# A change to a kernel

A Trainium2 kernel in Tile for eight cores. Each change is traced through the code before it is run; then its result is given, and at the end why.

## The inputs

From the reference program:

~~~python
kernel_name = 'mk_seq_postln_d1_jaxref_r4_69a562'
_drawn_inputs = setup_float32
def setup_float32(seed: int=0):
    np.random.seed(seed)
    _w = jnp.asarray
    def _L0_attn_setup():
        import jax, jax.numpy as jnp
        import numpy as np
        B, L, D = (2, 512, 256)
        H, HD = (16, 64)
        LD = 64
        key = jax.random.key(0)
        ks = jax.random.split(key, 6)
        s = lambda fan_in: 1.0 / np.sqrt(fan_in)
        x_bld = jax.random.normal(ks[0], (B, L, D), dtype=jnp.float32)
        Wq = jax.random.normal(ks[1], (D, H, HD), dtype=jnp.float32) * s(D)
        Wkv_down = jax.random.normal(ks[2], (D, LD), dtype=jnp.float32) * s(D)
        Wk_up = jax.random.normal(ks[3], (LD, H, HD), dtype=jnp.float32) * s(LD)
        Wv_up = jax.random.normal(ks[4], (LD, H, HD), dtype=jnp.float32) * s(LD)
        Wout = jax.random.normal(ks[5], (H, HD, D), dtype=jnp.float32) * s(H * HD)
        return {'x_bld': x_bld, 'Wq': Wq, 'Wkv_down': Wkv_down, 'Wk_up': Wk_up, 'Wv_up': Wv_up, 'Wout': Wout}
    _L0_attn_in = _L0_attn_setup()
    def _L0_ffn_setup():
        import math
        import jax, jax.numpy as jnp
        import numpy as np
        CAPACITY_FACTOR = 1.25
        key = jax.random.key(0)
        ks = jax.random.split(key, 5)
        B, S, H, F, E = (4, 1024, 256, 256, 32)
        scale_in = 1.0 / math.sqrt(H)
        scale_mid = 1.0 / math.sqrt(F)
        return {'x': jax.random.normal(ks[0], (B, S, H), dtype=jnp.float32), 'w_router': jax.random.normal(ks[1], (H, E), dtype=jnp.float32) * scale_in, 'w_gate': jax.random.normal(ks[2], (E, H, F), dtype=jnp.float32) * scale_in, 'w_up': jax.random.normal(ks[3], (E, H, F), dtype=jnp.float32) * scale_in, 'w_down': jax.random.normal(ks[4], (E, F, H), dtype=jnp.float32) * scale_mid}
    _L0_ffn_in = _L0_ffn_setup()
    _d = {'L0_attn_x_bld': _L0_attn_in['x_bld'], 'L0_attn_Wq': _L0_attn_in['Wq'], 'L0_attn_Wkv_down': _L0_attn_in['Wkv_down'], 'L0_attn_Wk_up': _L0_attn_in['Wk_up'], 'L0_attn_Wv_up': _L0_attn_in['Wv_up'], 'L0_attn_Wout': _L0_attn_in['Wout'], 'L0_ffn_w_router': _L0_ffn_in['w_router'], 'L0_ffn_w_gate': _L0_ffn_in['w_gate'], 'L0_ffn_w_up': _L0_ffn_in['w_up'], 'L0_ffn_w_down': _L0_ffn_in['w_down']}
    _x0 = _d['L0_attn_x_bld']
    _d['L0_attn_x_bld'] = jax.random.normal(jax.random.fold_in(jax.random.key(0), 1), (8, 1024, 256), dtype=_x0.dtype)
    del _x0
    return _d
def setup_float32(seed=0):
    import zlib
    import numpy as np
    out = dict(_drawn_inputs(seed))
    spreads = {}
    factors = {}
    for name, (base, spread) in spreads.items():
        noise = np.random.default_rng([zlib.crc32(name.encode()), seed]).standard_normal(out[name].shape)
        drawn = base * np.exp(spread * noise) if base else spread * noise
        out[name] = jnp.asarray(drawn.astype(out[name].dtype))
    for name, factor in factors.items():
        out[name] = (out[name] * factor).astype(out[name].dtype)
    return out
def setup_inputs():
    return {k: jnp.asarray(v).astype(jnp.bfloat16) for k, v in setup_float32(0).items()}
~~~

## The kernel

This version passes the check below.

~~~python
from collections import deque
import numpy as np
import concourse.bass as bass
import concourse.tile as tile
from concourse.libnrt import get_dma_mask_from_physical, logical_to_physical_core_id
from concourse.replica_groups import CoreAddress
from concourse import mybir
BF = mybir.dt.bfloat16
F16 = mybir.dt.float16
F32 = mybir.dt.float32
I32 = mybir.dt.int32
U32 = mybir.dt.uint32
ACT = mybir.ActivationFunctionType
ALU = mybir.AluOpType
AX = mybir.AxisListType
L, D, H, LD, E, F = 1024, 256, 16, 64, 32, 256
NP = H // 2
CAP = 320
S = 32
NJ = E * S // 128
EPS = 1e-5
GROUPS = [(0, 3), (3, 3), (6, 2)]
ALLC = [list(range(8))]
def input_shard_spec():
    return {"L0_attn_x_bld": (("core_a", "core_b", "hbm"), None, None)}
def kernel(tc, ins, outs):
    nc = tc.nc
    x = ins["L0_attn_x_bld"]
    Wq, Wkvd, Wku, Wvu, Wo = (ins["L0_attn_" + n] for n in ("Wq", "Wkv_down", "Wk_up", "Wv_up", "Wout"))
    Wr, Wg, Wu, Wd = (ins["L0_ffn_w_" + n] for n in ("router", "gate", "up", "down"))
    out = outs[0]
    with (
        tc.sbuf_pool(name="const", bufs=1) as cp,
        tc.sbuf_pool(name="work", bufs=2) as wp,
        tc.sbuf_pool(name="pp", bufs=10) as pp,
        tc.tile_pool(name="dram", bufs=1, space=bass.MemoryType.DRAM) as dp,
        tc.tile_pool(name="ps_s", bufs=5, space=bass.MemoryType.PSUM) as ps_s,
        tc.tile_pool(name="ps_y", bufs=1, space=bass.MemoryType.PSUM) as ps_y,
        tc.tile_pool(name="ps_m", bufs=2, space=bass.MemoryType.PSUM) as ps_m,
    ):
        xv = x[0].rearrange("(t p) d -> p t d", p=128)
        xt = [cp.tile([128, n, D], BF, name=f"xt{g}") for g, (_, n) in enumerate(GROUPS)]
        wqv = Wq.rearrange("(k p) h e -> p k (h e)", p=128)
        wqa = cp.tile([128, 2, 128], BF, name="wqa")
        wqb = cp.tile([128, 2, 384], BF, name="wqb")
        wqc = cp.tile([128, 2, 512], BF, name="wqc")
        wku = cp.tile([64, H * LD], BF, name="wku")
        wkv1 = cp.tile([128, 2, 64], BF, name="wkv1")
        wvu = cp.tile([64, H * LD], BF, name="wvu")
        wo = cp.tile([128, NP, D], BF, name="wo", tag="r")
        wr = cp.tile([128, 2, E], BF, name="wr")
        nc.sync.dma_start(xt[0][:], xv[:, 0:3, :])
        nc.scalar.dma_start(wqa[:], wqv[:, :, 0:128])
        nc.scalar.dma_start(wku[:], Wku.rearrange("c h e -> c (h e)"))
        nc.sync.dma_start(wkv1[:], Wkvd.rearrange("(k p) c -> p k c", p=128))
        nc.sync.dma_start(xt[1][:], xv[:, 3:6, :])
        nc.scalar.dma_start(wqb[:], wqv[:, :, 128:512])
        nc.sync.dma_start(xt[2][:], xv[:, 6:8, :])
        nc.sync.dma_start(wqc[:], wqv[:, :, 512:1024])
        nc.sync.dma_start(wvu[:], Wvu.rearrange("c h e -> c (h e)"))
        nc.sync.dma_start(wo[:], Wo.rearrange("(a b) e o -> (b e) a o", b=2))
        nc.sync.dma_start(wr[:], Wr.rearrange("(k p) e -> p k e", p=128))
        def wqs(p, k):
            if p == 0:
                return wqa[:, k, :]
            if p < 4:
                return wqb[:, k, (p - 1) * 128 : p * 128]
            return wqc[:, k, (p - 4) * 128 : (p - 3) * 128]
        ident = cp.tile([128, 128], BF, name="ident")
        nc.gpsimd.memset(ident[:], 0.0)
        nc.gpsimd.affine_select(ident[:], ident[:], [[-1, 128]], ALU.not_equal, 1.0, base=0, channel_multiplier=1)
        bd = cp.tile([128, NP, 128], BF, name="bd", tag="bd")
        nc.gpsimd.memset(bd[:], 0.0)
        wvT = cp.tile([128, NP, 128], BF, name="wvT")
        nc.gpsimd.memset(wvT[:], 0.0)
        tri = cp.tile([128, 128], BF, name="tri")
        nc.gpsimd.memset(tri[:], 1.0)
        nc.gpsimd.affine_select(tri[:], tri[:], [[1, 128]], ALU.is_gt, 0.0, base=0, channel_multiplier=-1)
        ones = cp.tile([128, 128], BF, name="ones")
        nc.gpsimd.memset(ones[:], 1.0)
        iot = cp.tile([128, E * S], F16, name="iot")
        nc.gpsimd.iota(iot[:], [[1, E * S]], base=0, channel_multiplier=0, allow_small_or_imprecise_dtypes=True)
        iof = cp.tile([128, E], F32, name="iof")
        nc.gpsimd.iota(iof[:], [[1, E]], base=0, channel_multiplier=0, allow_small_or_imprecise_dtypes=True)
        one0 = cp.tile([16, 128], F32, name="one0")
        nc.gpsimd.memset(one0[:], 0.0)
        nc.gpsimd.memset(one0[0:1, :], 1.0)
        zt = cp.tile([128, 1, D], BF, name="zt")
        nc.gpsimd.memset(zt[:], 0.0)
        wgu = cp.tile([128, E, 2, 2 * F], BF, name="wgu")
        wd = cp.tile([128, E, 2, D], BF, name="wd")
        xs = [dp.tile([E * S, D], BF, name=f"xs{g}") for g in range(2)]
        ys = [dp.tile([E * S, D], BF, name=f"ys{g}") for g in range(2)]
        for c in range(0, E, 4):
            nc.sync.dma_start(wgu[:, c : c + 4, :, 0:F], Wg[c : c + 4].rearrange("e (k p) f -> p e k f", p=128))
            nc.sync.dma_start(wgu[:, c : c + 4, :, F : 2 * F], Wu[c : c + 4].rearrange("e (k p) f -> p e k f", p=128))
            nc.sync.dma_start(wd[:, c : c + 4], Wd[c : c + 4].rearrange("e (k p) f -> p e k f", p=128))
            if c in (4, 8):
                nc.sync.dma_start(xs[c // 4 - 1][:].rearrange("(a p) d -> p a d", p=128), zt[:].broadcast_to([128, NJ, D]))
        pid = nc.sync.partition_id()
        below = nc.inline_tensor(np.tril(np.ones((8, 8), np.float32), -1), name="below_tab")
        rmask = cp.tile([16, 8], F32, name="rmask")
        nc.sync.dma_start(rmask[:], below[bass.ds(pid, 1), :].broadcast_to([16, 8]))
        load = {"a": 0.0, "v": 0.0}
        def vcopy(o, i):
            nc.vector.tensor_copy(o, i)
        def acopy(o, i):
            nc.scalar.activation(o, i, ACT.Copy)
        def evac(o, i):
            cols = int(np.prod(i.shape[1:]))
            a, v = cols / 1.2 + 51, cols / 0.96 + 65
            if load["a"] + a < load["v"] + v:
                load["a"] += a
                acopy(o, i)
            else:
                load["v"] += v
                vcopy(o, i)
        wkvd = cp.tile([128, 2, 128], BF, name="wkvd")
        xT = [cp.tile([128, 2, n * 128], BF, name=f"xT{g}") for g, (_, n) in enumerate(GROUPS)]
        latT = [cp.tile([128, n * 128], BF, name=f"latT{g}") for g, (_, n) in enumerate(GROUPS)]
        lat = [cp.tile([128, n, LD + 1], BF, name=f"lat{g}") for g, (_, n) in enumerate(GROUPS)]
        tile_of = {}
        for g, (t0, n) in enumerate(GROUPS):
            for t in range(n):
                tile_of[t0 + t] = (g, t)
        def prep_x(g, cpy):
            n = GROUPS[g][1]
            pt = ps_m.tile([128, 2, n * 128], BF, name="pxt", tag="m")
            for t in range(n):
                for k in range(2):
                    nc.tensor.transpose(pt[:, k, t * 128 : t * 128 + 128], xt[g][:, t, k * 128 : k * 128 + 128], ident[:])
            cpy(xT[g][:], pt[:])
        def prep_lat(g, cpy):
            n = GROUPS[g][1]
            pl = ps_m.tile([128, n * 128], F32, name="pl", tag="m")
            for k in range(2):
                nc.tensor.matmul(pl[:], wkvd[:, k, :], xT[g][:, k, :], start=k == 0, stop=k == 1)
            cpy(latT[g][:], pl[:])
            nc.vector.memset(lat[g][:, :, LD : LD + 1], 1.0)
            pn = ps_m.tile([128, n, LD], F32, name="pn", tag="m")
            for t in range(n):
                for k in range(2):
                    nc.tensor.matmul(pn[:, t, :], xT[g][:, k, t * 128 : t * 128 + 128], wkvd[:, k, 0:LD], start=k == 0, stop=k == 1)
            vcopy(lat[g][:, :, 0:LD], pn[:])
        wqT = cp.tile([128, NP, 256], BF, name="wqT", tag="wqT")
        wqf = [cp.tile([128, 2, 128], BF, name=f"wqf{p}") for p in range(NP)]
        def blockdiag(dst, src):
            pv = ps_m.tile([128, NP, 64], BF, name="pv", tag="m")
            for p in range(NP):
                nc.tensor.transpose(pv[:, p, :], src[:, p * 128 : p * 128 + 128], ident[0:64, 0:64])
            vcopy(dst[0:64, :, 0:64], pv[0:64])
            vcopy(dst[64:128, :, 64:128], pv[64:128])
        def fold_t(p0, p1, cpy):
            pq = ps_m.tile([128, p1 - p0, 256], BF, name="pq", tag="m")
            for p in range(p0, p1):
                for k in range(2):
                    nc.tensor.transpose(pq[:, p - p0, k * 128 : k * 128 + 128], wqs(p, k), ident[:])
            cpy(wqT[:, p0:p1, :], pq[:])
        def fold_q(p, cpy):
            pw = ps_m.tile([128, 2, 128], F32, name="pw", tag="m")
            for k in range(2):
                nc.tensor.matmul(pw[:, k, :], wqT[:, p, k * 128 : k * 128 + 128], bd[:, p, :], start=True, stop=True)
            cpy(wqf[p][:], pw[:])
        w2 = cp.tile([128, NP, D], BF, name="w2")
        def fold_out(p):
            pw = ps_m.tile([128, 2, D], F32, name="pw2", tag="m")
            for j in range(2):
                nc.tensor.matmul(pw[:, j, :], wvT[:, p + j, :], wo[:, p + j, :], start=True, stop=True)
            vcopy(w2[:, p : p + 2, :], pw[:])
        qTs = {}
        def proj(g, p):
            W = GROUPS[g][1] * 128
            pq = ps_m.tile([128, W], F32, name="pqp", tag="m")
            for k in range(2):
                nc.tensor.matmul(pq[:], wqf[p][:, k, :], xT[g][:, k, :], start=k == 0, stop=k == 1)
            qT = wp.tile([128, W], BF, name="qT", tag="qT", bufs=4)
            evac(qT[:], pq[:])
            qTs[g, p] = qT
        yns = [cp.tile([128, n, H * LD], BF, name=f"yn{g}", tag=f"yn{g % 2}") for g, (_, n) in enumerate(GROUPS)]
        rcs = cp.tile([128, len(GROUPS), NP, 6], F32, name="rcs")
        pys = {}
        def score(batch):
            tiles = []
            for segs in batch:
                ss = [ps_s.tile([128, 512], F32, name="s", tag="s") for _ in range(2)]
                for g, p, kt, q0, nq, o in segs:
                    kg, kk = tile_of[kt]
                    for h in range(2):
                        nc.tensor.matmul(
                            ss[h][:, o * 128 : (o + nq) * 128],
                            latT[kg][64 * h : 64 * h + 64, kk * 128 : kk * 128 + 128],
                            qTs[g, p][64 * h : 64 * h + 64, q0 * 128 : (q0 + nq) * 128],
                            start=True,
                            stop=True,
                        )
                tiles.append(ss)
            res = []
            for segs, ss in zip(batch, tiles):
                w = (segs[-1][5] + segs[-1][4]) * 128
                pts = []
                for h in range(2):
                    pt = pp.tile([128, 512], BF, name="pt", tag="p")
                    load["a"] += w / 1.2 + 51
                    nc.scalar.activation(pt[:, 0:w], ss[h][:, 0:w], ACT.Exp, scale=0.125)
                    dg = [o for g, p, kt, q0, nq, o in segs if kt == GROUPS[g][0] + q0]
                    while dg:
                        m = 1
                        while m < len(dg) and dg[m] == dg[0] + m:
                            m += 1
                        v = pt[:, dg[0] * 128 : (dg[0] + m) * 128].rearrange("p (m q) -> p m q", m=m)
                        nc.gpsimd.affine_select(v, v, [[0, m], [1, 128]], ALU.is_ge, 0.0, base=0, channel_multiplier=-1)
                        dg = dg[m:]
                    pts.append(pt)
                res.append((segs, pts))
            return res
        def pv_parts(batch):
            parts = []
            for segs, pts in batch:
                for sg in segs:
                    if not parts or parts[-1][0] != sg[:2]:
                        parts.append((sg[:2], []))
                    parts[-1][1].append((sg, pts))
            return parts
        def pv(part):
            (g, p), items = part
            t0, n = GROUPS[g]
            first = (g, p) not in pys
            if first:
                pys[g, p] = ps_y.tile([128, n, 2, LD + 1], F32, name="py", tag="y")
            py = pys[g, p]
            for (_, _, kt, q0, nq, o), pts in items:
                kg, kk = tile_of[kt]
                for h in range(2):
                    for qt in range(q0, q0 + nq):
                        nc.tensor.matmul(
                            py[:, qt, h, :],
                            pts[h][:, (o + qt - q0) * 128 : (o + qt - q0 + 1) * 128],
                            lat[kg][:, kk, :],
                            start=first,
                            stop=kt == max(0, t0 + qt - 1),
                            skip_group_check=True,
                        )
                        first = False
            sg = items[-1][0]
            if (g, p, sg[2], sg[3] + sg[4] - 1) in lastb:
                rc = rcs[:, g, p, 0 : 2 * n].rearrange("p (q h o) -> p q h o", h=2, o=1)
                nc.vector.reciprocal(rc, py[:, :, :, LD : LD + 1])
                nc.vector.tensor_tensor(
                    yns[g][:, :, p * 128 : p * 128 + 128].rearrange("p q (h c) -> p q h c", h=2),
                    py[:, :, :, 0:LD],
                    rc.broadcast_to([128, n, 2, LD]),
                    ALU.mult,
                )
                load["v"] += 102 + n * 128 / 0.96 + 70
                return p == NP - 1
            return False
        def rsqrt(var, n, tag):
            ve = wp.tile([128, n], F32, name="ve", tag=tag + "ve")
            nc.vector.tensor_scalar(ve[:], var, EPS, None, ALU.add)
            ti = wp.tile([128, n], I32, name="ti", tag=tag + "ti")
            nc.vector.tensor_scalar(ti[:], ve[:].bitcast(I32), 1, None, ALU.arith_shift_right)
            y = wp.tile([128, n], F32, name="y", tag=tag + "y")
            nc.vector.tensor_scalar(y[:].bitcast(I32), ti[:], -1.0, float(0x5F3759DF), ALU.mult, ALU.add)
            for _ in range(2):
                a = wp.tile([128, n], F32, name="a", tag=tag + "a")
                nc.vector.tensor_tensor(a[:], y[:], y[:], ALU.mult)
                nc.vector.scalar_tensor_tensor(a[:], a[:], -0.5, ve[:], ALU.mult, ALU.mult)
                y2 = wp.tile([128, n], F32, name="y2", tag=tag + "y")
                nc.vector.scalar_tensor_tensor(y2[:], a[:], 1.5, y[:], ALU.add, ALU.mult)
                y = y2
            return y
        def layernorm(r, n, o, tag):
            st = wp.tile([128, n, 6], F32, name="st", tag=tag + "st")
            mv = wp.tile([128, n, 2], F32, name="mv", tag=tag + "mv")
            for t in range(n):
                nc.vector.bn_stats(st[:, t, :], r[:, t, :])
                nc.vector.bn_aggr(mv[:, t, :], st[:, t, :])
            rs = rsqrt(mv[:, :, 1], n, tag)
            for t in range(n):
                nc.vector.tensor_scalar(o[:, t, :], r[:, t, :], mv[:, t, 0:1], rs[:, t : t + 1], ALU.subtract, ALU.mult)
        st_ = {}
        state = {"hold": 0, "tail": False}
        def post(g, tail):
            t0, n = GROUPS[g]
            c1 = acopy if tail else evac
            r = cp.tile([128, n, D], F32, name=f"r{g}", tag="r")
            for t in range(n):
                pyt = ps_m.tile([128, NP, 128], BF, name="pyt", tag="m")
                for p in range(NP):
                    nc.tensor.transpose(pyt[:, p, :], yns[g][:, t, p * 128 : p * 128 + 128], ident[:])
                yT = wp.tile([128, NP, 128], BF, name="yT", tag="yT")
                c1(yT[:], pyt[:])
                yield 520
                po = ps_m.tile([128, D], F32, name="po", tag="m")
                for p in range(NP):
                    nc.tensor.matmul(po[:], yT[:, p, :], w2[:, p, :], start=p == 0, stop=p == NP - 1)
                nc.vector.tensor_tensor(r[:, t, :], po[:], xt[g][:, t, :], ALU.add)
                yield 1050
            x1 = cp.tile([128, n, D], BF, name=f"x1{g}")
            layernorm(r, n, x1, "l1")
            yield -4
            x1T = cp.tile([128, 2, n * 128], BF, name=f"x1T{g}", tag="x1T")
            px = ps_m.tile([128, 2, n * 128], BF, name="px", tag="m")
            for t in range(n):
                for k in range(2):
                    nc.tensor.transpose(px[:, k, t * 128 : t * 128 + 128], x1[:, t, k * 128 : k * 128 + 128], ident[:])
            c1(x1T[:], px[:])
            yield 390
            pl = ps_m.tile([128, n, E], F32, name="plg", tag="m")
            for t in range(n):
                for k in range(2):
                    nc.tensor.matmul(pl[:, t, :], x1T[:, k, t * 128 : t * 128 + 128], wr[:, k, :], start=k == 0, stop=k == 1)
            lg = wp.tile([128, n, E], F32, name="lg", tag="lg")
            vcopy(lg[:], pl[:])
            mx = wp.tile([128, n, 8], F32, name="mx", tag="mx")
            ix = wp.tile([128, n, 8], U32, name="ix", tag="ix")
            for t in range(n):
                nc.vector.max(mx[:, t, :], lg[:, t, :])
                nc.vector.max_index(ix[:, t, :], mx[:, t, :], lg[:, t, :])
            ixf = wp.tile([128, n, 1], F32, name="ixf", tag="ixf")
            vcopy(ixf[:], ix[:, :, 0:1])
            oh = cp.tile([128, n, E], BF, name=f"oh{g}")
            nc.vector.tensor_tensor(
                oh[:], iof[:].unsqueeze(1).broadcast_to([128, n, E]), ixf[:].broadcast_to([128, n, E]), ALU.is_equal
            )
            yield -3
            pr = ps_m.tile([128, n + 1, E], F32, name="pr", tag="m")
            for t in range(n):
                for u in range(t):
                    nc.tensor.matmul(pr[:, t, :], ones[:], oh[:, u, :], start=u == 0, stop=False)
                nc.tensor.matmul(pr[:, t, :], tri[:], oh[:, t, :], start=t == 0, stop=True)
            for t in range(n):
                nc.tensor.matmul(pr[:, n, :], ones[:], oh[:, t, :], start=t == 0, stop=t == n - 1)
            cnt = cp.tile([128, E], F32, name=f"cnt{g}")
            vcopy(cnt[:], pr[:, n, :])
            tmp = wp.tile([128, n, E], F32, name="tmp", tag="tmp")
            nc.vector.tensor_tensor(tmp[:], pr[:, 0:n, :], oh[:], ALU.mult)
            rk = cp.tile([128, n, 1], F32, name=f"rk{g}")
            nc.vector.tensor_reduce(rk[:], tmp[:], AX.X, ALU.add)
            big = wp.tile([128, n, 1], F32, name="big", tag="big")
            nc.vector.tensor_scalar(big[:], rk[:], float(S), 1.0e6, ALU.is_ge, ALU.mult)
            nc.vector.tensor_tensor(big[:], big[:], rk[:], ALU.add)
            slf = cp.tile([128, n, 1], F32, name=f"slf{g}")
            nc.vector.scalar_tensor_tensor(slf[:], ixf[:], float(S), big[:], ALU.mult, ALU.add)
            lm = wp.tile([128, n, E], F32, name="lm", tag="lm")
            nc.vector.tensor_tensor(lm[:], lg[:], mx[:, :, 0:1].broadcast_to([128, n, E]), ALU.subtract)
            le = wp.tile([128, n, E], F32, name="le", tag="le")
            nc.scalar.activation(le[:], lm[:], ACT.Exp)
            st_[g] = dict(x1=x1, oh=oh, cnt=cnt, rk=rk, slf=slf, le=le)
        def gate(g):
            n = GROUPS[g][1]
            gs = wp.tile([128, n, 1], F32, name="gs", tag="gs")
            nc.vector.tensor_reduce(gs[:], st_[g]["le"][:], AX.X, ALU.add)
            gt = cp.tile([128, n, 1], F32, name=f"gt{g}")
            nc.vector.reciprocal(gt[:], gs[:])
            st_[g]["gt"] = gt
        def ffn(xsT, yl):
            def up(j):
                if state["tail"]:
                    pg = ps_s.tile([128, 512], F32, name="pg", tag="s")
                else:
                    pg = ps_m.tile([128, 512], F32, name="pg", tag="m")
                for k in range(2):
                    for i in range(4):
                        nc.tensor.matmul(
                            pg[32 * i : 32 * i + 32, :],
                            xsT[:, k, j * 128 + i * S : j * 128 + (i + 1) * S],
                            wgu[:, 4 * j + i, k, :],
                            start=k == 0,
                            stop=k == 1,
                            skip_group_check=True,
                            tile_position=(0, 32 * i),
                        )
                th = wp.tile([128, F], BF, name="th", tag="th")
                load["a"] += 270
                load["v"] += 670
                nc.scalar.activation(th[:], pg[:, 0:F], ACT.Tanh, scale=0.5)
                sg = wp.tile([128, F], BF, name="sg", tag="sg")
                nc.vector.scalar_tensor_tensor(sg[:], th[:], 1.0, pg[:, 0:F], ALU.add, ALU.mult)
                h = wp.tile([128, F], BF, name="h", tag="h", bufs=4)
                nc.vector.scalar_tensor_tensor(h[:], sg[:], 0.5, pg[:, F : 2 * F], ALU.mult, ALU.mult)
                return h
            def tr(j, h):
                ph = ps_m.tile([128, 2, 128], BF, name="ph", tag="m")
                for f in range(2):
                    nc.tensor.transpose(ph[:, f, :], h[:, f * 128 : f * 128 + 128], ident[:])
                hT = wp.tile([128, 2, 128], BF, name="hT", tag="hT", bufs=3)
                (acopy if state["tail"] else evac)(hT[:], ph[:])
                return hT
            def down(j, hT):
                pd = ps_m.tile([128, D], F32, name="pd", tag="m")
                for f in range(2):
                    for i in range(4):
                        nc.tensor.matmul(
                            pd[32 * i : 32 * i + 32, :],
                            hT[:, f, i * S : i * S + S],
                            wd[:, 4 * j + i, f, :],
                            start=f == 0,
                            stop=f == 1,
                            skip_group_check=True,
                            tile_position=(0, 32 * i),
                        )
                (evac if not state["tail"] else acopy if j % 2 else vcopy)(yl[:, j, :], pd[:])
            hs, hTs = {}, {}
            for j in range(NJ + 4):
                if j < NJ:
                    hs[j] = up(j)
                if 0 <= j - 4 < NJ:
                    down(j - 4, hTs.pop(j - 4))
                yield 900
                if 0 <= j - 2 < NJ:
                    hTs[j - 2] = tr(j - 2, hs.pop(j - 2))
                    yield 150
        def moe_dma(g):
            n = GROUPS[g][1]
            x1, slf = st_[g]["x1"], st_[g]["slf"]
            sl = cp.tile([128, n], U32, name=f"sl{g}")
            vcopy(sl[:], slf[:, :, 0])
            gate(g)
            yield -1
            prev = []
            for t in range(n):
                sc = nc.gpsimd.indirect_dma_start(
                    out=xs[g][:],
                    out_offset=bass.IndirectOffsetOnAxis(ap=sl[:, t : t + 1], axis=0),
                    in_=x1[:, t, :],
                    in_offset=None,
                    bounds_check=E * S - 1,
                    oob_is_err=False,
                )
                for a in prev:
                    tc.declare_no_dep(sc.ins, a.ins, reason="distinct rows")
                prev.append(sc)
                yield -1
            xsl = cp.tile([128, NJ, D], BF, name=f"xsl{g}", tag="xsl")
            ld = nc.sync.dma_start(xsl[:], xs[g][:].rearrange("(a p) d -> p a d", p=128))
            for a in prev:
                tc.add_manual_dep(
                    ld.ins, a.ins.name, mybir.DependencyInfo(mybir.DependencyClass.Sync, mybir.DependencyReason.DATA), reason="scattered rows"
                )
            yield -6
            xsT = cp.tile([128, 2, E * S], BF, name=f"xsT{g}", tag="xsT")
            for a in range(0, NJ, 4):
                pz = ps_m.tile([128, 2, 512], BF, name="pz", tag="m")
                for i in range(4):
                    for k in range(2):
                        nc.tensor.transpose(pz[:, k, i * 128 : i * 128 + 128], xsl[:, a + i, k * 128 : k * 128 + 128], ident[:])
                evac(xsT[:, :, a * 128 : a * 128 + 512], pz[:])
                yield 520
            yl = cp.tile([128, NJ, D], BF, name=f"yl{g}", tag="yl")
            yield from ffn(xsT, yl)
            nc.sync.dma_start(ys[g][:].rearrange("(a p) d -> p a d", p=128), yl[:])
            og = cp.tile([128, n, D], BF, name=f"og{g}")
            nc.vector.memset(og[:], 0.0)
            yield -6
            for t in range(n):
                nc.gpsimd.indirect_dma_start(
                    out=og[:, t, :],
                    out_offset=None,
                    in_=ys[g][:],
                    in_offset=bass.IndirectOffsetOnAxis(ap=sl[:, t : t + 1], axis=0),
                    bounds_check=E * S - 1,
                    oob_is_err=False,
                )
            st_[g]["og"] = [og[:, t, :] for t in range(n)]
        def moe_pe(g):
            n = GROUPS[g][1]
            x1, slf = st_[g]["x1"], st_[g]["slf"]
            P = cp.tile([128, n, E * S], BF, name="P", tag="wqT")
            for t in range(n):
                nc.vector.tensor_scalar(P[:, t, :], iot[:], slf[:, t, :], None, ALU.is_equal)
            xsT = cp.tile([128, 2, E * S], BF, name="xsTp", tag="xsT")
            for c in range(2):
                for k in range(2):
                    px = ps_s.tile([128, 512], F32, name="pxs", tag="s")
                    for t in range(n):
                        nc.tensor.matmul(
                            px[:], x1[:, t, k * 128 : k * 128 + 128], P[:, t, c * 512 : c * 512 + 512], start=t == 0, stop=t == n - 1
                        )
                    (vcopy, acopy)[k](xsT[:, k, c * 512 : c * 512 + 512], px[:])
            PT = cp.tile([128, NJ, n * 128], BF, name="PT", tag="bd")
            for c in range(0, NJ, 4):
                pz = ps_m.tile([128, 4, n * 128], BF, name="pzt", tag="m")
                for j in range(4):
                    for t in range(n):
                        nc.tensor.transpose(pz[:, j, t * 128 : t * 128 + 128], P[:, t, (c + j) * 128 : (c + j + 1) * 128], ident[:])
                (vcopy, acopy)[c // 4](PT[:, c : c + 4, :], pz[:])
            yl = cp.tile([128, NJ, D], BF, name="ylp", tag="yl")
            for _ in ffn(xsT, yl):
                pass
            gate(g)
            po = ps_m.tile([128, n, D], F32, name="pog", tag="m")
            for t in range(n):
                for j in range(NJ):
                    nc.tensor.matmul(
                        po[:, t, :], PT[:, j, t * 128 : t * 128 + 128], yl[:, j, :], start=j == 0, stop=j == NJ - 1, skip_group_check=True
                    )
            st_[g]["og"] = [po[:, t, :] for t in range(n)]
        prep_x(0, vcopy)
        vcopy(wkvd[:, :, 0:64], wkv1[:])
        vcopy(wkvd[:, :, 64:128], wkv1[:])
        blockdiag(bd, wku)
        fold_t(0, 1, acopy)
        prep_lat(0, acopy)
        fold_q(0, vcopy)
        fold_t(1, 4, acopy)
        proj(0, 0)
        fold_q(1, vcopy)
        def setup():
            prep_x(1, evac)
            yield 400
            prep_lat(1, evac)
            yield 600
            prep_x(2, evac)
            yield 300
            prep_lat(2, evac)
            yield 400
            blockdiag(wvT, wvu)
            yield 300
            for p in range(0, NP, 2):
                fold_out(p)
                yield 280
        blocks, lastb = [], set()
        for g, (t0, n) in enumerate(GROUPS):
            for p in range(NP):
                blocks += [(g, p, t0 + q, q) for q in range(n)]
                blocks += [(g, p, kt, q) for kt in range(t0 + n) for q in range(max(0, kt - t0 + 1), n)]
                lastb.add(blocks[-1])
        t0s = [t0 for t0, _ in GROUPS]
        steps = []
        for i in range(0, len(blocks), 4):
            segs = []
            for o, (g, p, kt, q) in enumerate(blocks[i : i + 4]):
                if segs and segs[-1][:3] == (g, p, kt) and segs[-1][3] + segs[-1][4] == q and kt != t0s[g] + segs[-1][3]:
                    segs[-1] = segs[-1][:4] + (segs[-1][4] + 1, segs[-1][5])
                else:
                    segs.append((g, p, kt, q, 1, o))
            steps.append(segs)
        order = [(g, p) for g in range(len(GROUPS)) for p in range(NP)]
        need = {}
        for i, segs in enumerate(steps):
            for sg in segs:
                need.setdefault(sg[:2], i // 2)
        bg = deque([setup()])
        def run_bg():
            if state["hold"] > 0:
                state["hold"] -= 1
                return
            while bg:
                try:
                    c = next(bg[0])
                except StopIteration:
                    bg.popleft()
                    continue
                if c < 0:
                    state["hold"] = -c
                return
        done = []
        nproj, nfold = 2, 2
        proj(0, 1)
        ordered = tc.manual_schedule(engines={mybir.EngineType.PE, mybir.EngineType.Activation})
        ordered.__enter__()
        for b in range(len(steps) // 2 + 1):
            batch = steps[2 * b : 2 * b + 2]
            lo = max(0, 2 * b - 3)
            hi = max(0, 2 * b - 1) if batch else len(steps)
            parts = deque(pv_parts(done[lo:hi]))
            jobs = []
            while nfold < NP and need[order[nfold]] <= b + 2:
                jobs.append((fold_q, (nfold, evac)))
                nfold += 1
            if b == 0:
                jobs.append((fold_t, (4, 8, evac)))
            while nproj < len(order) and need[order[nproj]] <= b + 1:
                jobs.append((proj, order[nproj]))
                nproj += 1
            nfill = max(0, 3 - len(jobs))
            def do_part():
                part = parts.popleft()
                if pv(part) and part[0][0] < 2:
                    bg.append(post(part[0][0], False))
                    bg.append(moe_dma(part[0][0]))
            def do_job():
                nonlocal nfill
                if jobs:
                    f, a = jobs.pop(0)
                    f(*a)
                elif nfill:
                    nfill -= 1
                    run_bg()
            if len(parts) > 1:
                do_part()
            if batch:
                done += score(batch)
            do_job()
            while parts:
                do_part()
                do_job()
            while jobs or nfill:
                do_job()
        ordered.__exit__(None, None, None)
        state["tail"] = True
        while 1 not in st_:
            for _ in bg.popleft():
                pass
        for _ in post(2, True):
            pass
        fos = []
        def accept(g, thr):
            n = GROUPS[g][1]
            d = st_[g]
            tmp = wp.tile([128, n, E], F32, name="tmp2", tag="tmp")
            nc.vector.tensor_tensor(tmp[:], d["oh"][:], thr[:].unsqueeze(1).broadcast_to([128, n, E]), ALU.mult)
            th = wp.tile([128, n, 1], F32, name="tht", tag="tht")
            nc.vector.tensor_reduce(th[:], tmp[:], AX.X, ALU.add)
            ac = cp.tile([128, n, 1], F32, name=f"ac{g}")
            nc.vector.tensor_tensor(ac[:], d["rk"][:], th[:], ALU.is_lt)
            nc.vector.tensor_tensor(ac[:], ac[:], d["gt"][:], ALU.mult)
            nc.vector.tensor_tensor(d["x1"][:], d["x1"][:], d["x1"][:], ALU.add)
            d["ac"] = ac
        def finalize(g):
            t0, n = GROUPS[g]
            d = st_[g]
            r2 = cp.tile([128, n, D], F32, name="r2", tag="r")
            for t in range(n):
                nc.vector.scalar_tensor_tensor(r2[:, t, :], d["og"][t], d["ac"][:, t, :], d["x1"][:, t, :], ALU.mult, ALU.add)
            fo = cp.tile([128, n, D], BF, name=f"fo{g}", tag=("xsl", "yn1", "yn0")[g])
            layernorm(r2, n, fo, "l2")
            nc.sync.dma_start(out[0].rearrange("(t p) d -> p t d", p=128)[:, t0 : t0 + n, :], fo[:])
            fos.append(fo)
        def send(cc):
            for arm in tc.SwitchCoreId([mybir.EngineType.Pool, mybir.EngineType.SP], n=128):
                me = arm.logical % 8
                phys = [logical_to_physical_core_id(arm.logical - me + r, arm.node_id_4) for r in range(8)]
                masks = [get_dma_mask_from_physical(phys[r], phys[0]) for r in range(8)]
                dst = CoreAddress.from_physical(phys[0])
                if me == 0:
                    cc.wait_entry_barrier(synchronizes=[])
                for g, (t0, n) in enumerate(GROUPS):
                    if me == 0:
                        cc.wait_inc(cc.sems[g], sum(m.bit_count() for m in masks[1:]), acquire=[allos[g][:]])
                        for r in range(1, 8):
                            nc.sync.dma_start(
                                out[r].rearrange("(t p) d -> p t d", p=128)[:, t0 : t0 + n, :],
                                allos[g][r].rearrange("p (t d) -> p t d", t=n),
                            )
                    else:
                        cc.remote_dma(
                            allos[g][me],
                            fos[g][:].rearrange("p t d -> p (t d)"),
                            remote_sem=cc.sems[g],
                            pid=dst.pnc,
                            routing_id=dst.rid,
                            dma_engine_mask=masks[me],
                        )
        mine = cp.tile([16, E], F32, name="mine")
        nc.vector.tensor_tensor(mine[:], st_[0]["cnt"][0:16, :], st_[1]["cnt"][0:16, :], ALU.add)
        nc.vector.tensor_tensor(mine[:], mine[:], st_[2]["cnt"][0:16, :], ALU.add)
        every = cp.tile([16, 8, E], F32, name="every")
        allos = [dp.tile([8, 128, n * D], BF, name=f"allo{g}") for g, (_, n) in enumerate(GROUPS)]
        with tc.collective(replica_groups=ALLC, shared_outs=[every[:]] + [a[:] for a in allos], sems=4) as cc:
            inc = cc.remote_dma_broadcast_einops(every[:], mine[:], remote_sem=cc.sems[3], repeat="R p f -> S p R f")
            cc.wait_inc(cc.sems[3], inc, acquire=[every[:]])
            for b in bg:
                for _ in b:
                    pass
            ev = wp.tile([16, 8, E], F32, name="ev", tag="ev")
            nc.vector.tensor_tensor(ev[:], every[:], rmask[:].unsqueeze(2).broadcast_to([16, 8, E]), ALU.mult)
            off = wp.tile([16, E], F32, name="off", tag="off")
            nc.vector.tensor_reduce(off[:], ev[:].rearrange("p r e -> p e r"), AX.X, ALU.add)
            po = ps_m.tile([128, E], F32, name="pof", tag="m")
            nc.tensor.matmul(po[:], one0[:], off[:], start=True, stop=True)
            thr = [cp.tile([128, E], F32, name=f"thr{g}") for g in range(3)]
            nc.vector.tensor_scalar(thr[0][:], po[:], -1.0, float(CAP), ALU.mult, ALU.add)
            for g in range(2):
                nc.vector.tensor_tensor(thr[g + 1][:], thr[g][:], st_[g]["cnt"][:], ALU.subtract)
                accept(g, thr[g])
                finalize(g)
            moe_pe(2)
            accept(2, thr[2])
            finalize(2)
            send(cc)
~~~

## The check

Each version is built for the chip and then run in the instruction-level simulator with its race detector on. The run must end, and the outputs must be finite and agree with the reference within bounds. A version can fail by a data race, a semaphore race, a deadlock, NaN or inf, wrong values, a read of memory that it has not written, or a refusal by the build. The simulator fills memory that was never written with NaN and refuses most reads of bytes that still belong to an earlier tile. Tile gives a tile its slot at its first write; tiles of one tag take their slots in the order in which the code first writes them, while other ready work may be reordered; a deadlock over slots is found when the kernel is built.

## Change 1, to the kernel above

~~~diff
--- before.py
+++ after.py
@@ -244,13 +244,14 @@
             sg = items[-1][0]
             if (g, p, sg[2], sg[3] + sg[4] - 1) in lastb:
                 rc = rcs[:, g, p, 0 : 2 * n].rearrange("p (q h o) -> p q h o", h=2, o=1)
-                nc.vector.reciprocal(rc, py[:, :, :, LD : LD + 1])
-                nc.vector.tensor_tensor(
-                    yns[g][:, :, p * 128 : p * 128 + 128].rearrange("p q (h c) -> p q h c", h=2),
-                    py[:, :, :, 0:LD],
-                    rc.broadcast_to([128, n, 2, LD]),
-                    ALU.mult,
-                )
+                with tc.high_priority():
+                    nc.vector.reciprocal(rc, py[:, :, :, LD : LD + 1])
+                    nc.vector.tensor_tensor(
+                        yns[g][:, :, p * 128 : p * 128 + 128].rearrange("p q (h c) -> p q h c", h=2),
+                        py[:, :, :, 0:LD],
+                        rc.broadcast_to([128, n, 2, LD]),
+                        ALU.mult,
+                    )
                 load["v"] += 102 + n * 128 / 0.96 + 70
                 return p == NP - 1
             return False
@@ -354,7 +355,7 @@
             gt = cp.tile([128, n, 1], F32, name=f"gt{g}")
             nc.vector.reciprocal(gt[:], gs[:])
             st_[g]["gt"] = gt
-        def ffn(xsT, yl):
+        def ffn(xsT, yl, silu=False):
             def up(j):
                 if state["tail"]:
                     pg = ps_s.tile([128, 512], F32, name="pg", tag="s")
@@ -371,14 +372,18 @@
                             skip_group_check=True,
                             tile_position=(0, 32 * i),
                         )
-                th = wp.tile([128, F], BF, name="th", tag="th")
                 load["a"] += 270
                 load["v"] += 670
-                nc.scalar.activation(th[:], pg[:, 0:F], ACT.Tanh, scale=0.5)
-                sg = wp.tile([128, F], BF, name="sg", tag="sg")
-                nc.vector.scalar_tensor_tensor(sg[:], th[:], 1.0, pg[:, 0:F], ALU.add, ALU.mult)
+                th = wp.tile([128, F], BF, name="th", tag="th")
                 h = wp.tile([128, F], BF, name="h", tag="h", bufs=4)
-                nc.vector.scalar_tensor_tensor(h[:], sg[:], 0.5, pg[:, F : 2 * F], ALU.mult, ALU.mult)
+                if silu:
+                    nc.scalar.activation(th[:], pg[:, 0:F], ACT.Silu)
+                    nc.vector.tensor_tensor(h[:], th[:], pg[:, F : 2 * F], ALU.mult)
+                else:
+                    nc.scalar.activation(th[:], pg[:, 0:F], ACT.Tanh, scale=0.5)
+                    sg = wp.tile([128, F], BF, name="sg", tag="sg")
+                    nc.vector.scalar_tensor_tensor(sg[:], th[:], 1.0, pg[:, 0:F], ALU.add, ALU.mult)
+                    nc.vector.scalar_tensor_tensor(h[:], sg[:], 0.5, pg[:, F : 2 * F], ALU.mult, ALU.mult)
                 return h
             def tr(j, h):
                 ph = ps_m.tile([128, 2, 128], BF, name="ph", tag="m")
@@ -486,7 +491,7 @@
                         nc.tensor.transpose(pz[:, j, t * 128 : t * 128 + 128], P[:, t, (c + j) * 128 : (c + j + 1) * 128], ident[:])
                 (vcopy, acopy)[c // 4](PT[:, c : c + 4, :], pz[:])
             yl = cp.tile([128, NJ, D], BF, name="ylp", tag="yl")
-            for _ in ffn(xsT, yl):
+            for _ in ffn(xsT, yl, True):
                 pass
             gate(g)
             po = ps_m.tile([128, n, D], F32, name="pog", tag="m")
@@ -578,7 +583,7 @@
             def do_part():
                 part = parts.popleft()
                 if pv(part) and part[0][0] < 2:
-                    bg.append(post(part[0][0], False))
+                    bg.appendleft(post(part[0][0], False))
                     bg.append(moe_dma(part[0][0]))
             def do_job():
                 nonlocal nfill
~~~

### Trace

1. The hunks in diff order.
 - `pv`: the reciprocal and the multiply move under `tc.high_priority()`; they touch `rcs`, the PSUM tile `py` (tag "y") and `yns[g]`.
 - `ffn`: gains a flag `silu`, default False.
 - `up`: `th` is declared later. With the flag, ScalarE computes Silu of `pg[:, 0:F]` into `th`, and one VectorE multiply writes `h`. Otherwise the old three instructions remain.
 - `moe_pe`: passes True.
 - `do_part`: `bg.append(post(...))` becomes `bg.appendleft(post(...))`, which changes the order in which background generators are advanced. They touch `w2`, `wo`, tag "r", tag "m" and more.

2. High priority. Does raising the pair lose an ordering? The reciprocal reads `py[:, :, :, LD : LD + 1]` and writes `rc`; the multiply reads `py` and `rc`. Both dependencies are recorded on the tiles, and priority only chooses among ready instructions. The `py` slot is freed after the multiply, as before. The VectorE order may shift, but each access keeps its producer. This closes.

3. Silu path. Is each operand legal? `th` is BF in SBUF, written by ScalarE from PSUM. The multiply reads `th` from SBUF and `pg[:, F : 2 * F]` from PSUM: one PSUM tensor input, which the Trainium skill's PSUM page allows for VectorE. Silu(g) equals g·sigmoid(g), and the old form (tanh(g/2)+1)·g·0.5 is the same function, so the scale agrees: the 0.5 is dropped with the tanh. `Silu` is listed as an activation function. All 128 rows of `pg` are written by the four 32-row tiles. With the flag False, `th` is declared before `h` and written before it; `sg` is unchanged. Nothing here fails.

4. Background order. The deque starts as `deque([setup()])`. `setup` yields 9 times: prep_x(1), prep_lat(1), prep_x(2), prep_lat(2), blockdiag(wvT), then fold_out(0), (2), (4), (6). The question is whether `setup` is finished when `post(0)` enters at the left.

5. Blocks per pair. Group 0: 3 diagonal plus 2+1 = 6, so 48 blocks over 8 pairs. Group 1: 3 + 9 + 2 + 1 = 15, so 120. Four blocks make a step, so group 0 covers steps 0 to 11, and step 12 starts pair (1, 0). First blocks 0, 6, 12, 18, 24, 30, 36, 42 give steps 0, 1, 3, 4, 6, 7, 9, 10 and `need` 0, 0, 1, 2, 3, 3, 4, 5. For group 1, (1,0) is block 48, step 12, need 6; (1,1) is block 63, step 15, need 7; (1,2) is block 78, step 19, need 9.

6. Jobs per batch, with `nfill = max(0, 3 - len(jobs))`, `nproj, nfold = 2, 2`.
 - b=0: fold_q 2 and 3, fold_t, proj (0,2): 4 jobs, nfill 0.
 - b=1: fold_q 4 and 5, proj (0,3): 3, nfill 0.
 - b=2: fold_q 6, proj (0,4) and (0,5): 3, nfill 0.
 - b=3: fold_q 7, proj (0,6): 2, nfill 1.
 - b=4: proj (0,7): nfill 2.
 - b=5: proj (1,0): nfill 2.
 - b=6: proj (1,1): nfill 2.
 - b=7: nothing with need at most 8: nfill 3.
 The final `while jobs or nfill` uses up every fill. No negative yield occurs in `setup`, so no call is held. Before b=7 there are 1+2+2+2 = 7 calls: `setup` has run through fold_out(2).

7. Batch 7. `lo = 11`, `hi = 13`, so the parts come from steps 11 and 12. Step 11 holds blocks 44 to 47, all of (0,7); step 12 is (1,0). Two parts, so `if len(parts) > 1: do_part()` runs before any job. The last segment of (0,7) is in `lastb`, `p == NP - 1`, so `pv` returns True and `post(0)` is placed left of the unfinished `setup`. fold_out(4) and fold_out(6) are still to come. With the old `append`, calls 8 and 9 would have run them first.

8. What `post(0)` does there. Call 8 runs the transposes of `yns[0]` and the copy to `yT`. Call 9 issues `nc.tensor.matmul(po[:], yT[:, p, :], w2[:, p, :], ...)` for p = 0 to 7. `w2[:, 4:8, :]` is written only by fold_out(4) and fold_out(6), which are not yet written in the code stream. The read has no earlier writer, so it would take never-written bytes.

9. Tag "r" in pool `cp`, bufs=1: `wo` and then `r0`. The first write of `r0` is `nc.vector.tensor_tensor(r[:, t, :], po[:], xt[g][:, t, :], ALU.add)` in call 9. `r0` needs the slot of `wo`, and `wo` is freed only after all its readers, among them `nc.tensor.matmul(pw[:, j, :], wvT[:, p + j, :], wo[:, p + j, :], ...)` of fold_out(4) and fold_out(6).

10. Can those PE reads run first? `tc.manual_schedule(engines={mybir.EngineType.PE, ...})` holds PE to written order. `run_bg` always advances `bg[0]`, so `setup` resumes only when `post(0)` is exhausted. Thus fold_out(4) stands after the `px` transposes of `x1`. These need layernorm, which needs `r0`, which needs the slot of `wo`, which needs fold_out(4). The cycle closes. Tag "m" with two buffers stalls sooner: `po` for t=0 and then for t=1 stay held by adds waiting for `r0`, leaving no slot for the next "m" tile on PE.

11. Remaining effect: `post(1)` overtakes `moe_dma(0)`. `le` has 2 buffers and group 0's is read by `gate(0)` on that generator's first call; the tail loop stops once `1 in st_`, and the later `for b in bg` drains the rest. No further fault is needed here.

12. Weighing. Two faults follow from one line: a read of unwritten `w2`, met only when the simulator runs, and a slot cycle over tag "r" that every schedule keeping PE order contains. The cycle is found while the kernel is built, so it is met first. The forecast is a deadlock at build, with the unwritten read as the second possibility.

Verdict before the run: it deadlocks (chance of passing: 3 in 100).

### Result

The version deadlocked.

~~~text
concourse.bass_interp.DeadlockException: Deadlock detected!
Tile r0_770 (needed by I-800, InstTensorTensor from kernel.py::298) is waiting for a slot of tag 'r' of pool 'const' (bufs=1); all of that tag's slots are held by wo_123.
Tile pyt_867 (needed by I-868, InstMatmult from kernel.py::291) is waiting for a slot of tag 'm' of pool 'ps_m' (bufs=2); all of that tag's slots are held by po_791, po_857.
If the tiles on a line above must be live at the same time, raise bufs= for their tag or give some of them another tag.
Core 0, ins I-869, InstMatmult from kernel.py::291 deadlocked waiting for instruction I-868, InstMatmult from kernel.py::291 to start in instruction I-869
Core 0, ins I-870, InstMatmult from kernel.py::291 deadlocked waiting for instruction I-868, InstMatmult from kernel.py::291 to start in instruction I-870
Core 0, ins I-872, InstMatmult from kernel.py::291 deadlocked waiting for instruction I-869, InstMatmult from kernels/tile_own_2
~~~

## Trying a fix

Steps 7, 9 and 10 found this: r0_770, needed by I-800, waits for wo_123 in tag 'r'. In tag 'm', po_791 and po_857 hold both slots, so pyt_867 blocks I-868. post(0) must follow setup; only post(1) may go left.

~~~diff
--- before.py
+++ after.py
@@ -584,5 +584,5 @@
                 part = parts.popleft()
                 if pv(part) and part[0][0] < 2:
-                    bg.appendleft(post(part[0][0], False))
+                    (bg.appendleft if part[0][0] else bg.append)(post(part[0][0], False))
                     bg.append(moe_dma(part[0][0]))
             def do_job():
~~~

post(0) now follows fold_out(4) and fold_out(6), so w2 is written and wo can be freed. post(1) enters at b=22, when moe_dma(0) has run gate(0) and is inside ffn; le2 can therefore take le0's slot. The suspended generator holds h tiles but no tag that post(1) needs. The remainder drains inside the collective. The remaining risk is a fault in the Silu path or the high-priority order that the deadlock hid. Chance of passing: 87 in 100.

The patched version passed the check.

The run confirms the patched version, on which no chip run was made. The patch cures the fault: group 0's `post` again queues behind `setup`, as before the change, while group 1's `post` still goes ahead of `moe_dma(0)`. It gives up only the overtaking of `setup`. The pass covers the Silu path and `tc.high_priority()` together with that order; no run tested either hunk alone. No other printed place needs mending.

## Why change 1 failed

`run_bg` advances only `bg[0]`, and PE keeps written order under `tc.manual_schedule`. A generator placed on the left must therefore not have PE work that waits for a slot which the overtaken one frees only after its own remaining PE work. Here `wo` gives up its single slot of tag "r" only after all of the `fold_out` matmuls. Before the change, `append` protected these lines: `setup` was exhausted before `post(0)` began, which also put the writes of `w2` before their reads.

On a chip. The build stops while the instructions are being ordered, so no program exists and nothing reaches a chip.

The trace in hindsight. Steps 6 to 10 decided it, and they hold: seven calls leave `fold_out(4)` and `fold_out(6)` unissued at b=7, and tag "r" closes the cycle. Step 10 also foresaw the "m" stall that the message prints.

The result settles which of the two faults comes first: the slot deadlock. The second fault, `post(0)` reading `w2[:, 4:8, :]` before any write, was never reached by a run; the patched version lacks it, since `setup` is exhausted before `post(0)` there.

To carry over. When a change moves a background generator ahead of another on an engine held to written order, count how far the overtaken one has got, and check whether its remaining work writes what the mover reads or must free a slot of a tag that the mover writes.
